# A change to a kernel

A Trainium2 kernel in raw Bass for eight cores. Each change is traced through the code before it is run; then its result is given, and at the end why.

## The inputs

The reference program's inputs, by name, type and shape, before any split over the cores:

~~~text
L0_attn_hidden_states: float32 [4, 4096, 1024]
L0_attn_Wqkv_kernel: float32 [1024, 3072]
L0_attn_Wqkv_bias: float32 [3072]
L0_attn_Wo_kernel: float32 [1024, 1024]
L0_attn_Wo_bias: float32 [1024]
L0_attn_rope_cache: float32 [256, 32, 2]
L0_ffn_W_r: float32 [1024, 1024]
L0_ffn_W_k: float32 [1024, 1024]
L0_ffn_W_v: float32 [1024, 1024]
L0_ffn_mu_r: float32 [1024]
L0_ffn_mu_k: float32 [1024]
~~~

## The kernel

This version passes the check below. Parts that the changes do not touch are left out, as marked.

~~~python
import numpy as np
import ml_dtypes
import concourse.bass as bass
import concourse.mybir as mybir
from concourse.bass_utils import run_bass_kernel_spmd
from contextlib import ExitStack
F32 = mybir.dt.float32
F16 = mybir.dt.float16
BF16 = mybir.dt.bfloat16
AF = mybir.ActivationFunctionType
ALU = mybir.AluOpType
AX = mybir.AxisListType
AP = bass.AP
NH, HD, DM = 16, 64, 1024
NT = 18
FIRST, LAST = 2, 17
GROUPS = {1: [[0, 1], [2, 3, 4, 5], [6, 7, 8, 9], [10, 11, 12, 13], [14, 15, 16, 17]],
          3: [[2, 3], [4, 5, 6, 7], [8, 9, 10, 11], [12, 13, 14, 15], [16, 17]]}
BLOCKS = {1: ["k0", "r0", "k1", "v0", "r1", "v1", "k2", "r2", "v2", "k3", "r3", "v3", "k4", "r4", "v4"],
          3: ["k0", "r0", "v0", "k1", "r1", "v1", "k2", "r2", "v2", "k3", "r3", "v3", "k4", "r4", "v4"]}
# ... lines 21 to 27 stand in the diff
        n, kn = 0, {"k": 0, "r": 0, "v": 0}
        for b in BLOCKS[st]:
            kind, g = b[0], int(b[1:])
            subs = range(8) if kind == "k" else [(i, js) for i in range(len(GROUPS[st][g])) for js in range(2)]
            for s in subs:
                order[st, kind, g, s] = n
                kind_no[st, kind, g, s] = kn[kind]
                n += 1
                kn[kind] += 1
        for kind in "krv":
            kind_no[st, kind, "all"] = kn[kind]
    return order, kind_no
UN, UK = units_of_ffn()
ORDER_KIND = {st: [None] * sum(1 for key in UN if key[0] == st) for st in GROUPS}
for _key, _n in UN.items():
    ORDER_KIND[_key[0]][_n] = (_key[1], UK[_key])
LN_LIST = [(1, t) for t in range(NT)] + [(2, t) for t in range(8)] + [(2, "H")] + [(2, t) for t in range(8, NT)]
LN_LIST += [(3, t) for t in range(FIRST, LAST + 1)]
LN = {key: n for n, key in enumerate(LN_LIST)}
PE_TRANSPOSED = 6
def tp_of(key):
# ... lines 49 to 55 stand in the diff
    count, at = [0] * 8, {}
    for ph, t in plan:
        count[slot(ph, t)] += 16
        at[ph, t] = count[slot(ph, t)]
    return at
BY_POOL = [(2, t) for t in range(NT)] + [(3, t) for t in range(FIRST, FIRST + 8)]
LD = slot_counts([(1, t) for t in range(NT)] + [(3, t) for t in range(FIRST + 8, LAST + 1)])
LD.update(slot_counts(BY_POOL))
STO = slot_counts([(1, t) for t in range(NT)] + [(3, t) for t in range(FIRST, LAST + 1)])
STO.update(slot_counts([(2, t) for t in range(FIRST, LAST + 1)]))
# ... lines 66 to 70 left out
def units_of_step(t):
# ... lines 72 to 79 left out
    if 1 <= t - 4 <= LAST:
# ... lines 81 to 84 left out
U2, EA, EO = {}, {}, {}
U2_LIST = []
for _t in range(STEPS):
    for _u in units_of_step(_t):
        if _u is not None:
            key = (_t,) + _u
            U2[key] = len(U2_LIST)
            U2_LIST.append(key)
            if _u[0] in "bo":
                EO[key] = len(EO) + 1
            else:
                EA[key] = len(EA) + 1
def kv_slot(t):
# ... lines 98 to 108 stand in the diff
    wqkvb_d = dt("wqkvb", [1, 3 * DM], F32, kind="ExternalInput").ap()
    bvt_d = dt("bvt", [128, 8], F32, kind="ExternalInput").ap()
    wo_d = dt("wo", [DM, DM], F32, kind="ExternalInput").ap()
    wob_d = dt("wob", [1, DM], F32, kind="ExternalInput").ap()
    wr_d = dt("wr", [DM, DM], F32, kind="ExternalInput").ap()
    wk_d = dt("wk", [DM, DM], F32, kind="ExternalInput").ap()
    wv_d = dt("wv", [DM, DM], F32, kind="ExternalInput").ap()
    mu_d = dt("mu", [128, 16], F32, kind="ExternalInput").ap()
    cs_d = dt("cs", [128, 2, 3, 64], F32, kind="ExternalInput").ap()
    ident_d = dt("identx", [128, 128], F16, kind="ExternalInput").ap()
    gates_d = dt("gates", [128, 3, 256], BF16, kind="ExternalInput").ap()
    bsel_d = dt("bsel", [128, 1], F32, kind="ExternalInput").ap()
# ... lines 121 to 130 stand in the diff
    gates_sb = sb("gates_sb", [128, 3, 256], BF16)
    mu_sb = sb("mu_sb", [128, 16], F32)
    negmu = sb("negmu", [128, 16], F32)
    bsel_sb = sb("bsel_sb", [128, 1], F32)
# ... lines 135 to 140 stand in the diff
    kq = sb("kq", [128, NT + 1, 2], F32)
    cb = sb("cb", [128, NT], F32)
    cbt = sb("cbt", [128, 2], F32)
    nrm = sb("nrm", [128, NH], F32)
# ... lines 145 to 162 stand in the diff
    with ExitStack() as s2:
        for n, s, d in ATT_TILES:
            att[n] = s2.enter_context(nc.sbuf_tensor(n, s, d))
    pj = st.enter_context(nc.psum_tensor("pj", [128, 2, 512], F32))
    pv = st.enter_context(nc.psum_tensor("pv", [128, 2, 512], F32))
    sc = st.enter_context(nc.psum_tensor("sc", [128, 2, 1024], F32))
    def bank(st_, n):
        b = (n + (2 if st_ == 3 else 0)) % 8
        if b < 2:
            return pj[:, b, :]
# ... lines 173 to 179 stand in the diff
        names += [f"{n}_{stg}" for n in ("pc", "mxk", "mxr", "mk", "mr", "mv", "ek", "er", "sq", "ev", "rd")]
    names += ["mu", "ea", "eo", "kb", "qb", "rk", "rq", "sqk", "sqq", "one", "kn", "qn", "nw", "nr", "kq", "cb", "zero",
# ... lines 182 to 198 stand in the diff
            s = n % 4
            g.wait_ge(S["stt"], n + 1)
# ... lines 201 to 224 stand in the diff
        for gr in (2, 3, 4):
# ... lines 226 to 237 stand in the diff
            g.wait_ge(S[sto_sem(1, t)], STO[1, t])
            load(2, t)
        for t in range(2):
            rstd(LN[2, t])
# ... lines 242 to 251 stand in the diff
            g.wait_ge(S[sto_sem(1, t)], STO[1, t])
            load(2, t)
        def stabiliser(i):
            a, b, c = window(i)
            g.wait_ge(S["kq"], i + 2)
            step(g.tensor_scalar(cbt[:, 0:1], kq[:, a, 0:1], kq[:, b, 0:1], kq[:, c, 0:1], ALU.max, ALU.max))
            g.wait_ge(S["pl"], own[0])
            step(g.tensor_tensor(cbt[:, 1:2], cbt[:, 0:1], kq[:, i + 1, 1:2], ALU.mult))
            g.wait_ge(S["pl"], own[0])
# ... lines 261 to 271 stand in the diff
            if FIRST <= t - 5 <= LAST:
                j = t - 5
                g.wait_ge(S["eo"], EO[t - 1, "o", 1])
# ... lines 275 to 281 stand in the diff
            if t == 18:
                for u in (2, 3):
                    rstd(LN[3, u])
            if t == 19:
                for u in (4, 5):
                    rstd(LN[3, u])
            if 1 <= t - 2 <= LAST:
                stabiliser(t - 2)
            if 10 <= t + 3 < NT:
                g.wait_ge(S[sto_sem(2, t - 5)], STO[2, t - 5])
                load(2, t + 3)
            if t >= 15:
                g.wait_ge(S[sto_sem(2, t - 5)], STO[2, t - 5])
                g.wait_ge(S[sto_sem(2, t - 13)], STO[2, t - 13])
                load(3, t - 13)
            if t == 6:
# ... lines 298 to 314 stand in the diff
        g.wait_ge(S[sto_sem(2, 9)], STO[2, 9])
# ... lines 316 to 324 stand in the diff
            src = x0_d if ph == 1 else xscr
            y.dma_start(xtile(ph, t), src[t * 128:(t + 1) * 128, :]).then_inc(S[ld_sem(ph, t)], 16)
        def ffn_transpose(stg, t):
            p = next(i for i, pr in enumerate(PAIRS[stg]) if t in pr[1])
            o = 16 + 128 * PAIRS[stg][p][1].index(t)
            y.wait_ge(S["ap"], LN[stg, t] + 1)
            if p >= 2:
                y.wait_ge(S[f"mxr_{stg}"], p - 1)
                y.wait_ge(S[f"pc_{stg}"], p)
            y.dma_start(lnf[:, p % 2, :, o:o + 128], ln_tm[:, LN[stg, t] % 2, :], transpose=True
                        ).then_inc(S[tp_of((stg, t))[0]], 16)
        def ffn_store(stg, t):
            g = next(i for i, tl in enumerate(GROUPS[stg]) if t in tl)
            y.wait_ge(S[f"rd_{stg}"], UK[stg, "v", g, (GROUPS[stg][g].index(t), 1)] + 1)
            dst = xscr[t * 128:(t + 1) * 128, :] if stg == 1 else out_d[(t - FIRST) * 128:(t - FIRST + 1) * 128, :]
            y.dma_start(dst, xtile(stg, t)).then_inc(S[sto_sem(stg, t)], 16)
# ... lines 341 to 345 left out
        def ffn_sync(stg):
            for g in range(len(GROUPS[stg])):
                for t in GROUPS[stg][g]:
                    ffn_store(stg, t)
                for t in GROUPS[stg][g]:
                    if t + 8 <= LAST:
# ... lines 352 to 355 left out
                if stg == 1 and g == 3:
                    for t in range(2):
                        y.wait_ge(S["ap"], LN[2, t] + 1)
                        if t == 0:
                            y.wait_ge(S["mxr_1"], len(PAIRS[1]))
                        y.dma_start(att["ln2fm"][:, t % 2, :, :], ln_tm[:, LN[2, t] % 2, :], transpose=True
                                    ).then_inc(S[tp_of((2, t))[0]], 16)
        ffn_sync(1)
        for t in range(STEPS):
            if 1 <= t <= NT + 1:
# ... lines 366 to 368 left out
                y.dma_start(nall[:, :, :], AP(nscr.tensor, 256 * (t - 1), [[0, 128], [2, 128], [1, 2]])
                            ).then_inc(S["nr"], 16)
            if t >= 1 and t + 1 < NT:
                y.wait_ge(S["ap"], LN[2, t + 1] + 1)
                y.wait_ge(S["mu"], U2[t - 1, "v", 1] + 1)
                y.dma_start(att["ln2fm"][:, (t + 1) % 2, :, :], ln_tm[:, LN[2, t + 1] % 2, :], transpose=True
                            ).then_inc(S[tp_of((2, t + 1))[0]], 16)
# ... lines 376 to 384 stand in the diff
                if t >= 5:
                    y.wait_ge(S["score"], 8 * (t - 4))
                if t == 0:
                    y.wait_ge(S["mu"], 1)
                y.dma_start(att["kT"][:, kv_slot(t), :, :], att["krot"][:, :], transpose=True).then_inc(S["tk"], 16)
            if 1 <= t < NT:
                y.wait_ge(S["rq"], t)
                if t >= 5:
                    y.wait_ge(S["score"], 8 * (t - 4))
                y.dma_start(att["qT"][:, t % 4, :, :], att["qrot"][:, :], transpose=True).then_inc(S["tq"], 16)
            if t <= NT:
                y.wait_ge(S["kn"], min(t + 1, NT))
                if t >= 2:
                    y.wait_ge(S["qn"], t - 1)
                y.dma_start(nscr[t:t + 1, :].rearrange("a (p b) -> (a p) b", b=2), knq[:, t, :]
# ... lines 400 to 407 stand in the diff
                        y.wait_ge(S["tk"], 16 * NT)
                        y.wait_ge(S["tq"], 16 * (NT - 1))
                        y.wait_ge(S["mu"], U2[LAST, "v", 1] + 1)
                    ffn_transpose(3, u)
        for t in (6, 7):
            ffn_transpose(3, t)
        ffn_sync(3)
        for t in range(LAST - 7, LAST + 1):
            y.wait_ge(S[sto_sem(3, t)], STO[3, t])
    def transposed(a, t):
        p = t // 2
        a.wait_ge(S["tpe"], t + 1)
# ... lines 420 to 422 left out
        a.activation(lnf[:, p % 2, :, 16 + 128 * (t % 2):144 + 128 * (t % 2)],
                     sc[:, t % 2, :].rearrange("p (c n) -> p c n", c=8), AF.Copy).then_inc(S["tev"], 1)
    def ffn_act(a, stg):
        for b in BLOCKS[stg]:
            kind, g = b[0], int(b[1:])
# ... lines 428 to 431 left out
            if stg == 1 and b == "r0":
                for t in range(4, PE_TRANSPOSED):
                    transposed(a, t)
            if kind == "k":
                kf = kfb[g % 2]
                for j in range(8):
# ... lines 438 to 442 left out
                    a.activation(kf[:, j, 0:n], bank(stg, UN[stg, "k", g, j])[:, 0:n], AF.Relu
# ... lines 444 to 447 left out
                                     ).then_inc(S[f"sq_{stg}"], 1)
                a.wait_ge(S[f"ek_{stg}"], UK[stg, "k", g, 7] + 1)
                a.activation(kf[:, 6:8, 0:n], kf[:, 6:8, 0:n], AF.Square).then_inc(S[f"sq_{stg}"], 1)
            elif kind == "r":
                for i in range(len(GROUPS[stg][g])):
                    for js in range(2):
                        a.wait_ge(S[f"mr_{stg}"], UK[stg, "r", g, (i, js)] + 1)
# ... lines 455 to 461 stand in the diff
            a.dma_start(xtile(1, t), x0_d[t * 128:(t + 1) * 128, :]).then_inc(S[ld_sem(1, t)], 16)
        load(0)
        load(1)
        a.dma_start(ident[:, :], ident_d).then_inc(S["idn"], 16)
        load(2)
        load(3)
        for o, i in ((mu_sb[:, :], mu_d), (bsel_sb[:, :], bsel_d), (gates_sb[:, :, :], gates_d)):
            a.dma_start(o, i).then_inc(S["cst"], 16)
        a.dma_start(t_sb[:, 0, 0:384], cs_d.rearrange("p a b d -> p (a b d)")).then_inc(S["cst"], 16)
        for t in range(4, 8):
            load(t)
        ffn_act(a, 1)
        for t in range(STEPS):
            i = t - 3
            for n in range(8):
                if 1 <= i <= LAST:
                    p = 8 * (i - 1) + n
# ... lines 479 to 487 stand in the diff
                u = un[n] if n < len(un) else None
                if u is not None and u[0] in "kqv":
                    name, js = u
                    key = (t, name, js)
                    src = pj[:, U2[key] % 2, :]
                    a.wait_ge(S["mu"], U2[key] + 1)
                    if name == "k":
# ... lines 495 to 497 left out
                        dst = att["k_tm"][:, 512 * js:512 * (js + 1)]
                    elif name == "q":
# ... lines 500 to 502 left out
                        dst = att["q_tm"][:, 512 * js:512 * (js + 1)]
                    else:
                        if t == 0:
                            a.wait_ge(S["zero"], 1)
                        if t >= 5:
                            a.wait_ge(S["pvd"], 8 * (t - 4))
                        dst = AP(att["vaug"], kv_slot(t) * NH * 65 + 65 * 8 * js, [[6 * NH * 65, 128], [65, 8], [1, 64]])
                    a.activation(dst, src, AF.Copy).then_inc(S["ea"], 1)
                if n == 3 and t < NT:
# ... lines 512 to 514 left out
                    a.activation(att["sqn"][:, :], att["k_tm"][:, :], AF.Square).then_inc(S["sqk"], 1)
                if n == 5 and 1 <= t < NT:
                    a.wait_ge(S["qb"], t)
                    a.wait_ge(S["kn"], t + 1)
                    a.activation(att["sqn"][:, :], att["q_tm"][:, :], AF.Square).then_inc(S["sqq"], 1)
# ... lines 520 to 524 left out
    def stats(v, key):
        n = LN[key]
        ph, t = key
        if t == "H":
# ... lines 529 to 537 left out
    def apply(v, key):
        n = LN[key]
        x = xtile(2, 1) if key[1] == "H" else xtile(*key)
        v.wait_ge(S["rs"], n + 1)
        if n >= 2:
            sem, val = tp_of(LN_LIST[n - 2])
            v.wait_ge(S[sem], val)
        v.tensor_scalar(ln_tm[:, n % 2, :], x, mv[:, n % 4, 0:1], mv[:, n % 4, 3:4], ALU.subtract, ALU.mult
                        ).then_inc(S["ap"], 1)
    def mix_delta(v, stg, p):
        g, tl, o = PAIRS[stg][p]
        b = p % 2
        col = AP(lnf, b * 8 * 272 + 15, [[2 * 8 * 272, 128], [272, 8], [1, 1]])
        end = AP(lnf, (1 - b) * 8 * 272 + 271, [[2 * 8 * 272, 128], [272, 8], [1, 1]])
        for t in tl:
            sem, val = tp_of((stg, t))
            v.wait_ge(S[sem], val)
        if stg == 1 and p == 0:
            v.memset(col, 0.0).then_inc(S["pc_1"], 1)
        elif stg == 3 and p == 0:
            v.wait_ge(S["hc"], 1)
            v.tensor_copy(col, AP(hcol, 0, [[8, 128], [1, 8], [1, 1]])).then_inc(S["pc_3"], 1)
        elif tl[0] == FIRST:
            v.wait_ge(S["cst"], 64)
            v.tensor_scalar(col, end, bsel_sb[:, 0:1], None, ALU.mult).then_inc(S[f"pc_{stg}"], 1)
        else:
            v.tensor_copy(col, end).then_inc(S[f"pc_{stg}"], 1)
        v.wait_ge(S[f"pc_{stg}"], p + 1)
        step(v.tensor_tensor(d_fm[:, :, :], lnf[:, b, :, 16:272], lnf[:, b, :, 15:271], ALU.subtract))
# ... lines 567 to 573 stand in the diff
            if g >= 2:
                last = 7 if which == "k" else (len(GROUPS[stg][g - 2]) - 1, 1)
                v.wait_ge(S[f"m{which}_{stg}"], UK[stg, which, g - 2, last] + 1)
        for c in range(lo, hi):
            inst = v.scalar_tensor_tensor(dst[:, c, o:o + 256], d_fm[:, c, :], negmu[:, moff + c:moff + c + 1],
                                          lnf[:, b, c, 16:272], ALU.mult, ALU.add)
        if hi == 8:
            inst.then_inc(S[f"mx{which}_{stg}"], 1)
# ... lines 582 to 590 left out
    def v_block(v, stg, g):
        n = len(GROUPS[stg][g])
        def residual(i, js):
            u = UK[stg, "v", g, (i, js)]
            x = xtile(stg, GROUPS[stg][g][i])[:, 512 * js:512 * (js + 1)]
            v.wait_ge(S[f"ev_{stg}"], u + 1)
            v.scalar_tensor_tensor(x, t_sb[:, u % 2, :], 0.25, x, ALU.mult, ALU.add).then_inc(S[f"rd_{stg}"], 1)
        before = None
        for i in range(n):
            for js in range(2):
                u = UK[stg, "v", g, (i, js)]
                v.wait_ge(S[f"er_{stg}"], UK[stg, "r", g, (i, js)] + 1)
# ... lines 603 to 609 stand in the diff
                    residual(*before)
                before = (i, js)
        residual(*before)
    def ffn_groups(v, stg):
        G = GROUPS[stg]
        for g in range(len(G)):
            v_block(v, stg, g)
# ... lines 617 to 624 left out
    def vector_program(v):
# ... lines 626 to 633 left out
        v.wait_ge(S["cst"], 64)
        step(v.tensor_scalar(negmu[:, :], mu_sb[:, :], 1.0, None, ALU.subtract))
        v.tensor_copy(rt[:, 0, :, :], AP(t_sb, 0, [[1024, 128], [64, 3], [1, 64]]))
        v.tensor_scalar(rt[:, 1, :, 0:32], AP(t_sb, 192, [[1024, 128], [64, 3], [1, 32]]), -1.0, None, ALU.mult)
        step(v.tensor_copy(rt[:, 1, :, 32:64], AP(t_sb, 224, [[1024, 128], [64, 3], [1, 32]])))
        mix(v, 1, 0)
        norm_pair(v, 1, 4, 5)
        mix(v, 1, 1)
        mix(v, 1, 2)
        ffn_groups(v, 1)
        v.wait_ge(S["mr_1"], UK[1, "r", "all"])
        v.wait_ge(S["mk_1"], UK[1, "k", "all"])
        v.memset(att["bo16"][:, :], 0.0)
        v.memset(AP(att["vaug"], 64, [[6 * NH * 65, 128], [65, 6 * NH], [1, 1]]), 1.0).then_inc(S["zero"], 1)
# ... lines 648 to 654 stand in the diff
        def norm(i, r):
            q = 4 * (i - 1) + r
            src = lambda off, w: AP(pv, (q % 2) * 512 + off, [[1024, 128], [65, 4], [1, w]])
            v.wait_ge(S["pvd"], 8 * (i - 1) + 2 * r + 2)
            step(v.tensor_scalar(zs[:, 0, :], src(64, 1), 1e-30, None, ALU.max))
            v.wait_ge(S["dve"], own[0])
            step(v.reciprocal(zs[:, 1, :], zs[:, 0, :]))
# ... lines 662 to 664 left out
            v.tensor_tensor(AP(att["attn_tm"], (i % 2) * DM + 256 * r, [[2 * DM, 128], [64, 4], [1, 64]]), src(0, 64),
                            AP(zs, 4, [[8, 128], [1, 4], [0, 64]]), ALU.mult).then_inc(S["nm"], 1)
        heads = lambda tl, off: AP(tl, off, [[DM, 128], [128, 8], [64, 2], [1, 64]])
        swapped = lambda tl: AP(tl, 32, [[DM, 128], [64, 16], [-32, 2], [1, 32]])
        halves = lambda tl: AP(tl, 0, [[DM, 128], [64, 16], [32, 2], [1, 32]])
        def rope_products(t, src):
            par = 2 if t == 1 else t % 2
            step(v.tensor_tensor(heads(att["t1"], 0), heads(src, 0),
                                 AP(rt, par * 64, [[384, 128], [0, 8], [0, 2], [1, 64]]), ALU.mult))
            step(v.tensor_tensor(halves(att["t2"]), swapped(src),
                                 AP(rt, 192 + par * 64, [[384, 128], [0, 16], [32, 2], [1, 32]]), ALU.mult))
        def k_bias(t):
            v.wait_ge(S["ea"], EA[t, "k", 1])
            if t == 0:
                v.wait_ge(S["gb"], 16)
            v.tensor_tensor(att["k_tm"][:, :], att["k_tm"][:, :], att["bqk"][:, DM:2 * DM], ALU.add
                            ).then_inc(S["kb"], 1)
        def k_rope_a(t):
            v.wait_ge(S["kb"], t + 1)
            rope_products(t, att["k_tm"])
        def k_rope_b(t):
# ... lines 686 to 688 left out
            v.tensor_tensor(att["krot"][:, :], att["t1"][:, :], att["t2"][:, :], ALU.add).then_inc(S["rk"], 1)
        def q_bias(t):
            v.wait_ge(S["ea"], EA[t, "q", 1])
            v.tensor_tensor(att["q_tm"][:, :], att["q_tm"][:, :], att["bqk"][:, 0:DM], ALU.add
                            ).then_inc(S["qb"], 1)
        def q_rope_a(t):
            v.wait_ge(S["qb"], t)
            rope_products(t, att["q_tm"])
        def q_rope_b(t):
# ... lines 698 to 700 left out
            v.tensor_tensor(att["qrot"][:, :], att["t1"][:, :], att["t2"][:, :], ALU.add).then_inc(S["rq"], 1)
        def max_norm(src, dst, sem, ready, val):
            v.wait_ge(S[ready], val)
            step(v.tensor_reduce(nrm[:, :], src[:, :].rearrange("p (h d) -> p h d", h=NH), AX.X, ALU.add))
            v.wait_ge(S["dve"], own[0])
            v.tensor_reduce(dst, nrm[:, :], AX.X, ALU.max).then_inc(S[sem], 1)
        def spread_norms(t):
            v.wait_ge(S["nr"], 16 * (t + 1))
            v.tensor_reduce(kq[:, t, :], nall[:, :, :].rearrange("p k b -> p b k"), AX.X, ALU.max
                            ).then_inc(S["kq"], 1)
        def out_half(t, js):
            h = slice(512 * js, 512 * (js + 1))
# ... lines 713 to 719 stand in the diff
                v.wait_ge(S["mu"], U2[t, "o", js] + 1)
                v.tensor_tensor(x, pj[:, U2[t, "o", js] % 2, :], x, ALU.add).then_inc(S["eo"], 1)
        def attended(i):
# ... lines 723 to 729 stand in the diff
                norm(i - 1, 2)
            if t >= 1 and t + 1 < NT:
                stats(v, (2, t + 1))
            if attended(i):
                gate(i, 1)
            if t >= 1 and t + 1 < NT:
                apply(v, (2, t + 1))
# ... lines 737 to 765 left out
            if t < NT:
                max_norm(att["sqn"], knq[:, t, 0:1], "kn", "sqk", t + 1)
# ... lines 768 to 779 left out
                mix_part(v, 3, 0, "k", 0, 4)
            if t == 20:
                mix_delta(v, 3, 1)
            if attended(i):
                gate(i, 6)
                norm(i, 1)
            if 1 <= t < NT:
# ... lines 787 to 807 stand in the diff
        mix(v, 3, 2)
        ffn_groups(v, 3)
    def transpose(t, i):
        t.wait_ge(S["ap"], i + 1)
        if i == 0:
            t.wait_ge(S["idn"], 16)
        if i >= 2:
            t.wait_ge(S["tev"], i - 1)
        for c in range(8):
            last = t.matmul(sc[:, i % 2, 128 * c:128 * (c + 1)], ln_tm[:, i % 2, 128 * c:128 * (c + 1)], ident[:, :],
# ... lines 818 to 829 stand in the diff
                    transpose(t, i)
            if stg == 1 and b == "r0":
                t.wait_ge(S["ek_1"], 8)
                for i in range(4, PE_TRANSPOSED):
                    transpose(t, i)
            for s in subs:
                u = UN[stg, kind, g, s]
                first = s in (0, (0, 0))
                if kind == "k" and first:
                    t.wait_ge(S[f"mxk_{stg}"], PAIRS_TO[stg][g])
                if kind == "r" and first:
                    t.wait_ge(S[f"mxr_{stg}"], PAIRS_TO[stg][g])
                if kind == "v" and first:
                    t.wait_ge(S[f"sq_{stg}"], 4 * (g + 1))
                if g == 0 and stg == 1 and kind == "k" and s in (0, 4):
                    t.wait_ge(S["wk0" if s == 0 else "wk1"], 16)
                if g == 0 and stg == 1 and kind == "r" and s in ((0, 0), (0, 1)):
# ... lines 847 to 854 stand in the diff
                    t.wait_ge(S["tev"], PE_TRANSPOSED)
                if u >= 8:
                    kind8, no8 = ORDER_KIND[stg][u - 8]
                    t.wait_ge(S[f"e{kind8}_{stg}"], no8 + 1)
                elif stg == 3:
                    t.wait_ge(S["exp"], 8 * LAST)
                    t.wait_ge(S["nm"], 4 * LAST)
                    if u >= 6:
                        t.wait_ge(S["eo"], EO[21, "o", u - 6])
# ... lines 864 to 876 stand in the diff
        ffn_pe(t, 1)
        def scores(i, n):
            p = 8 * (i - 1) + n
            if n == 0:
                t.wait_ge(S["tk"], 16 * min(i + 2, NT))
                t.wait_ge(S["tq"], 16 * i)
            if p >= 2:
                t.wait_ge(S["exp"], p - 1)
            for ci, w in enumerate(window(i)):
                for e in range(2):
                    h = slice(64 * e, 64 * e + 64)
                    last = t.matmul(sc[:, p % 2, 512 * e + 128 * ci:512 * e + 128 * (ci + 1)],
                                    att["kT"][h, kv_slot(w), n, :], att["qT"][h, i % 4, n, :], start=True, stop=True)
            last.then_inc(S["score"], 1)
        def values(i, n):
            p = 8 * (i - 1) + n
            q = p // 2
            t.wait_ge(S["gate"], p + 1)
            if n == 0:
                t.wait_ge(S["ea"], EA[min(i + 1, LAST), "v", 1])
            if n % 2 == 0 and q >= 2:
                t.wait_ge(S["nm"], q - 1)
            for e in range(2):
# ... lines 900 to 906 stand in the diff
        def unit(s, name, js):
# ... lines 908 to 914 stand in the diff
                sem, val = tp_of((2, s))
                t.wait_ge(S[sem], val)
            if name == "b" and js == 0:
                t.wait_ge(S["wo"], 128)
                t.wait_ge(S["gc"], 32)
            if name == "o" and js == 0:
# ... lines 921 to 924 left out
                t.wait_ge(S["ev_1"], UK[1, "v", "all"])
            elif U2_LIST[u - 2][1] in "bo":
                t.wait_ge(S["eo"], EO[U2_LIST[u - 2]])
            else:
                t.wait_ge(S["ea"], EA[U2_LIST[u - 2]])
            ps = pj[:, u % 2, :]
# ... lines 931 to 946 stand in the diff
            un = units_of_step(s)
            for n in range(8):
                if 1 <= s - 3 <= LAST:
                    scores(s - 3, n)
                if n < len(un) and un[n] is not None:
                    unit(s, *un[n])
                p = 8 * (s - 4) + n - 2
                if 0 <= p < 8 * LAST:
# ... lines 955 to 974 left out
def host_prep(inputs):
# ... lines 976 to 978 left out
    wo = np.ascontiguousarray(inputs["L0_attn_Wo_kernel"], dtype=np.float32)
# ... lines 980 to 983 left out
    wv = np.ascontiguousarray(inputs["L0_ffn_W_v"], dtype=np.float32).T.copy()
# ... lines 985 to 992 left out
    mu = np.concatenate([mu_r.reshape(8, 128).T, mu_k.reshape(8, 128).T], axis=1).copy()
# ... lines 994 to 999 left out
    first = np.concatenate([np.zeros_like(gA), gC], axis=1)
    last = np.concatenate([gA, np.zeros_like(gC)], axis=1)
    in_maps = []
    for core in range(8):
        b, h = core // 2, core % 2
        xs = np.zeros((NT * 128, DM), np.float32)
# ... lines 1006 to 1011 left out
        g1 = first if h == 0 else interior
        g2 = interior if h == 0 else last
# ... lines 1014 to 1018 left out
        in_maps.append(dict(
            x0=xs, wqkv=wqkv_p, wqkvb=wqkvb_p, bvt=bvt, wo=wo, wob=wob[None, :].copy(),
            wr=wr, wk=wk, wv=wv, mu=mu, cs=cs, identx=np.eye(128, dtype=np.float16), gates=np.ascontiguousarray(gates), bsel=bsel))
    return in_maps
_NC_CACHE = None
def kernel(**inputs):
# ... lines 1025 to 1029 left out
    out = np.empty((4, 4096, DM), np.float32)
    for core in range(8):
# ... lines 1032 to 1034 left out
~~~

## The check

Each version is built for the chip and then run in the instruction-level simulator with its race detector on. The run must end, and the outputs must be finite and agree with the reference within bounds. A version can fail by a data race, a semaphore race, a deadlock, NaN or inf, wrong values, a read of memory that it has not written, or a refusal by the build. The simulator fills memory that was never written with NaN and refuses most reads of bytes that still belong to an earlier tile.

## Change 1, to the kernel above

~~~diff
--- before.py
+++ after.py
@@ -21,7 +21,6 @@
 PAIRS = {st: [(g, tl[2 * i:2 * i + 2], 256 * i) for g, tl in enumerate(GROUPS[st]) for i in range(len(tl) // 2)]
          for st in GROUPS}
 PAIRS_TO = {st: [sum(1 for p in PAIRS[st] if p[0] <= g) for g in range(len(GROUPS[st]))] for st in GROUPS}
-XPAR = {1: 0, 3: 1}
 def units_of_ffn():
     order, kind_no = {}, {}
     for st in GROUPS:
@@ -49,7 +48,10 @@
     n = LN[key]
     if n < PE_TRANSPOSED:
         return "tev", n + 1
-    return f"tp{n % 2}", 16 * ((n - PE_TRANSPOSED) // 2 + 1)
+    if key == (2, "H"):
+        return "hw", 16
+    before = sum(1 for m in range(PE_TRANSPOSED, n + 1) if m % 2 == n % 2 and LN_LIST[m] != (2, "H"))
+    return f"tp{n % 2}", 16 * before
 def slot(ph, t):
     return t % 8 if ph == 1 else (t + 2) % 8
 def slot_counts(plan):
@@ -98,11 +100,8 @@
     return 5 if t == 1 else t % 5
 def window(i):
     return [0, 1, 2] if i == 1 else [i - 1, i, i + 1 if i < LAST else 1]
-SLOT_R, SLOT_K, SLOT_V, SLOT_Q2, SLOT_K2 = 0, 1, 2, 3, 4
-SLOT_V2, SLOT_O2 = SLOT_K, SLOT_R
-SLOTS = {1: dict(k=SLOT_K, r=SLOT_R, v=SLOT_V), 3: dict(k=SLOT_K2, r=SLOT_Q2, v=SLOT_V)}
 def build_nc():
-    nc = bass.Bass("TRN2", target_bir_lowering=False)
+    nc = bass.Bass("TRN2", target_bir_lowering=False, dynamic_dma_scratch_size=4096)
     dt = nc.dram_tensor
     x0_d = dt("x0", [NT * 128, DM], F32, kind="ExternalInput").ap()
     wqkv_d = dt("wqkv", [DM, 3 * DM], F32, kind="ExternalInput").ap()
@@ -121,10 +120,23 @@
     out_d = dt("out", [16 * 128, DM], F32, kind="ExternalOutput").ap()
     xscr = dt("xscr", [NT * 128, DM], F32).ap()
     nscr = dt("nscr", [NT + 1, 256], F32).ap()
+    hscr = dt("hscr", [1, DM], F16).ap()
     st = ExitStack()
     sb = lambda n, s, d: st.enter_context(nc.sbuf_tensor(n, s, d))
     xs_sb = sb("xs_sb", [128, 8, DM], F32)
-    w_sb = sb("w_sb", [128, 5, 8, DM], F16)
+    wk_sb = sb("wk_sb", [128, 8, DM], F16)
+    wr_sb = sb("wr_sb", [128, 8, DM], F16)
+    wv_sb = sb("wv_sb", [128, 8, DM], F16)
+    def shared(name, others):
+        with ExitStack() as s0:
+            tiles = [s0.enter_context(nc.sbuf_tensor(*o)) for o in others]
+        return [sb(name, [128, 8, DM], F16)] + tiles
+    wo_sb, th1 = shared("wo_sb", [("th1", [128, 4, DM], F32)])
+    wq_sb, th3 = shared("wq_sb", [("th3", [128, 4, DM], F32)])
+    wka_sb, xk30, xr30 = shared("wka_sb", [("xk30", [128, 8, 512], F16), ("xr30", [128, 8, 512], F16)])
+    wva_sb, xk31, xr31 = shared("wva_sb", [("xk31", [128, 8, 512], F16), ("xr31", [128, 8, 512], F16)])
+    FFN_W = dict(k=wk_sb, r=wr_sb, v=wv_sb)
+    ATT_W = dict(q=wq_sb, k=wka_sb, v=wva_sb, o=wo_sb)
     ln_tm = sb("ln_tm", [128, 2, DM], F16)
     ident = sb("ident", [128, 128], F16)
     row0 = sb("row0", [128, 128], F16)
@@ -135,6 +147,7 @@
     bns = sb("bns", [128, 2, 12], F32)
     mv = sb("mv", [128, 4, 4], F32)
     consts = sb("consts", [128, 2], F32)
+    hraw = sb("hraw", [128, 8], F16)
     hcol = sb("hcol", [128, 8], F16)
     knq = sb("knq", [128, NT + 1, 2], F32)
     nall = sb("nall", [128, 128, 2], F32)
@@ -145,18 +158,16 @@
     zs = sb("zs", [128, 2, 4], F32)
     rt = sb("rt", [128, 2, 3, 64], F16)
     ffn, att = {}, {}
-    FFN_TILES = [("lnf", [128, 2, 8, 272], F16), ("d_fm", [128, 8, 256], F16),
-                 ("xk1", [128, 8, 512], F16), ("xr1", [128, 8, 512], F16),
-                 ("kf1", [128, 8, 512], F16), ("xk0", [128, 8, 512], F16), ("xr0", [128, 8, 512], F16),
-                 ("kf0", [128, 8, 512], F16), ("th", [128, 4, DM], F32), ("t_sb", [128, 2, 512], F32)]
-    ATT_TILES = [("ln2fm", [128, 2, 8, 128], F16), ("k_tm", [128, DM], F16), ("q_tm", [128, DM], F16),
-                 ("krot", [128, DM], F16), ("qrot", [128, DM], F16), ("padB", [128, DM], F16), ("t1", [128, DM], F16),
-                 ("t2", [128, DM], F16), ("sqn", [128, DM], BF16),
-                 ("bqk", [128, 2 * DM], F16), ("hfm", [128, 8, 128], F16), ("padA", [128, 1280], F16),
+    FFN_TILES = [("lnf", [128, 2, 8, 272], F16), ("d_fm", [128, 8, 256], F16), ("t_sb", [128, 2, 512], F32),
+                 ("kf0", [128, 8, 512], F16), ("kf1", [128, 8, 512], F16),
+                 ("xk0", [128, 8, 512], F16), ("xr0", [128, 8, 512], F16),
+                 ("xk1", [128, 8, 512], F16), ("xr1", [128, 8, 512], F16)]
+    ATT_TILES = [("ln2fm", [128, 2, 8, 128], F16), ("bqk", [128, 2 * DM], F16), ("k_tm", [128, DM], F16),
+                 ("q_tm", [128, DM], F16), ("krot", [128, DM], F16), ("qrot", [128, DM], F16), ("t1", [128, DM], F16),
+                 ("t2", [128, DM], F16), ("sqn", [128, DM], BF16), ("attn_tm", [128, 2, DM], F16),
+                 ("probs", [128, 3, 768], BF16), ("attnfm", [128, 8, 128], F16), ("qT", [128, 4, 8, 128], F16),
                  ("kT", [128, 6, 8, 128], F16), ("vaug", [128, 6, NH * 65], F16),
-                 ("qT", [128, 4, 8, 128], F16), ("padC", [128, 4096], F16), ("probs", [128, 4, 768], BF16),
-                 ("attn_tm", [128, 2, DM], F16), ("attnfm", [128, 2, 8, 128], F16),
-                 ("bo_in", [1, DM], F16), ("bvt_sb", [128, 8], F16), ("bo16", [128, DM], F16)]
+                 ("bvt_sb", [128, 8], F16), ("bo16", [128, DM], F16)]
     with ExitStack() as s1:
         for n, s, d in FFN_TILES:
             ffn[n] = s1.enter_context(nc.sbuf_tensor(n, s, d))
@@ -173,7 +184,7 @@
         if b < 4:
             return pv[:, b - 2, :]
         return sc[:, (b - 4) // 2, 512 * (b % 2):512 * (b % 2) + 512]
-    names = ["cst", "idn", "wk0", "wk1", "wr0", "wr1", "wv", "wq", "wka", "wva", "wo", "w3k", "w3r", "gb", "gc", "tpe", "tev",
+    names = ["cst", "idn", "wk0", "wk1", "wr0", "wr1", "wv", "wq", "wka", "wva", "wo", "hw", "hr", "gb", "gc", "tpe", "tev",
              "tp0", "tp1", "stt", "rs", "ap", "dve", "pl", "pre", "hc"]
     names += [f"{n}{i}" for n in ("ld", "sto", "ldg", "stg") for i in range(8)]
     for stg in (1, 3):
@@ -182,17 +193,19 @@
               "tk", "tq", "ta", "score", "exp", "gate", "pvd", "nm"]
     S = {n: st.enter_context(nc.semaphore(n)) for n in names}
     xtile = lambda ph, t: xs_sb[:, slot(ph, t), :]
-    xkb = [ffn["xk0"], ffn["xk1"]]
-    xrb = [ffn["xr0"], ffn["xr1"]]
+    xkb = {1: [ffn["xk0"], ffn["xk1"]], 3: [xk30, xk31]}
+    xrb = {1: [ffn["xr0"], ffn["xr1"]], 3: [xr30, xr31]}
+    thb = {1: th1, 3: th3}
     kfb = [ffn["kf0"], ffn["kf1"]]
-    lnf, d_fm, th, t_sb = ffn["lnf"], ffn["d_fm"], ffn["th"], ffn["t_sb"]
+    lnf, d_fm, t_sb = ffn["lnf"], ffn["d_fm"], ffn["t_sb"]
+    bo_in = att["attn_tm"][0:1, 0, :]
     def gpsimd_program(g):
         own = [0]
         def step(inst):
             own[0] += 1
             return inst.then_inc(S["pl"], 1)
-        def weights(sl, src, cols, sem, lo=0, n=DM):
-            g.dma_start(w_sb[:, sl, :, lo:lo + n],
+        def weights(dst, src, cols, sem, lo=0, n=DM):
+            g.dma_start(dst[:, :, lo:lo + n],
                         AP(src.tensor, cols + lo, [[src.shape[1], 128], [128 * src.shape[1], 8], [1, n]])
                         ).then_inc(S[sem], 16)
         def rstd(n):
@@ -201,24 +214,24 @@
             step(g.tensor_scalar(mv[:, s, 2:3], mv[:, s, 1:2], 1e-5, None, ALU.add))
             g.wait_ge(S["pl"], own[0])
             g.tensor_tensor(mv[:, s, 3:4], mv[:, s, 2:3], consts[:, 0:1], ALU.pow).then_inc(S["rs"], 1)
-        def chunk(sl, src, cols, c, sem):
-            g.dma_start(w_sb[:, sl, c, :], AP(src.tensor, c * 128 * src.shape[1] + cols, [[src.shape[1], 128], [1, DM]])
+        def chunk(dst, src, cols, c, sem):
+            g.dma_start(dst[:, c, :], AP(src.tensor, c * 128 * src.shape[1] + cols, [[src.shape[1], 128], [1, DM]])
                         ).then_inc(S[sem], 16)
         def load(ph, t):
             src = xscr[t * 128:(t + 1) * 128, :]
             g.dma_start(xtile(ph, t), src).then_inc(S[ld_sem(ph, t)], 16)
         g.wait_ge(S["ld0"], 16)
         g.wait_ge(S["ld1"], 16)
-        weights(SLOT_K, wk_d, 0, "wk0", 0, 512)
+        weights(wk_sb, wk_d, 0, "wk0", 0, 512)
         g.wait_ge(S["pre"], 1)
         for n in range(2):
             rstd(n)
-        weights(SLOT_K, wk_d, 0, "wk1", 512, 512)
-        weights(SLOT_R, wr_d, 0, "wr0", 0, 512)
-        weights(SLOT_R, wr_d, 0, "wr1", 512, 512)
+        weights(wk_sb, wk_d, 0, "wk1", 512, 512)
         for n in range(2, 4):
             rstd(n)
-        weights(SLOT_V, wv_d, 0, "wv")
+        weights(wr_sb, wr_d, 0, "wr0", 0, 512)
+        weights(wr_sb, wr_d, 0, "wr1", 512, 512)
+        weights(wv_sb, wv_d, 0, "wv")
         for n in range(4, 6):
             rstd(n)
         done = 0
@@ -226,12 +239,14 @@
             for t in GROUPS[1][gr]:
                 rstd(LN[1, t])
             g.wait_ge(S["pc_1"], PAIRS_TO[1][gr])
-            upto = {2: 5, 3: 10, 4: 16}[gr]
+            upto = {2: 8, 3: 16, 4: 24}[gr]
             for c in range(done, upto):
                 if c < 8:
-                    chunk(SLOT_K2, wqkv_d, DM, c, "wka")
+                    chunk(wka_sb, wqkv_d, DM, c, "wka")
+                elif c < 16:
+                    chunk(wva_sb, wqkv_d, 2 * DM, c - 8, "wva")
                 else:
-                    chunk(SLOT_Q2, wqkv_d, 0, c - 8, "wq")
+                    chunk(wq_sb, wqkv_d, 0, c - 16, "wq")
             done = upto
         for t in range(4):
             g.wait_ge(S[sto_sem(1, t + 10)], STO[1, t + 10])
@@ -242,10 +257,9 @@
         g.wait_ge(S["mxr_1"], len(PAIRS[1]))
         g.dma_start(att["bqk"][:, :], AP(wqkvb_d.tensor, 0, [[0, 128], [1, 2 * DM]])).then_inc(S["gb"], 16)
         g.wait_ge(S["mk_1"], UK[1, "k", "all"])
-        weights(SLOT_V2, wqkv_d, 2 * DM, "wva")
         g.wait_ge(S["mr_1"], UK[1, "r", "all"])
         g.wait_ge(S["rd_1"], UK[1, "v", "all"])
-        g.dma_start(att["bo_in"][:, :], wob_d).then_inc(S["gc"], 16)
+        g.dma_start(bo_in, wob_d).then_inc(S["gc"], 16)
         g.dma_start(att["bvt_sb"][:, :], bvt_d).then_inc(S["gc"], 16)
         for t in range(4, 8):
             g.wait_ge(S[sto_sem(1, t + 10)], STO[1, t + 10])
@@ -261,11 +275,6 @@
             step(g.tensor_tensor(cbt[:, 0:1], cbt[:, 1:2], consts[:, 1:2], ALU.pow))
             g.wait_ge(S["pl"], own[0])
             g.tensor_scalar(cb[:, i:i + 1], cbt[:, 0:1], -0.125, None, ALU.mult).then_inc(S["cb"], 1)
-        def w3_chunk(c):
-            if c < 8:
-                chunk(SLOT_K2, wk_d, 0, c, "w3k")
-            else:
-                chunk(SLOT_Q2, wr_d, 0, c - 8, "w3r")
         for t in range(STEPS):
             if t >= 1 and t + 1 < NT:
                 rstd(LN[2, t + 1])
@@ -275,7 +284,7 @@
                 g.dma_start(xscr[j * 128:(j + 1) * 128, :], xtile(2, j)).then_inc(S[sto_sem(2, j)], 16)
             if t < 4:
                 for c in (2 * t, 2 * t + 1):
-                    chunk(SLOT_O2, wo_d, 0, c, "wo")
+                    chunk(wo_sb, wo_d, 0, c, "wo")
             if t == 4:
                 g.wait_ge(S["ap"], LN[2, 0] + 1)
                 load(2, 8)
@@ -298,17 +307,6 @@
                 rstd(LN[2, "H"])
                 g.wait_ge(S["ap"], LN[2, "H"] + 1)
                 load(2, 9)
-            if t == LAST:
-                g.wait_ge(S["mu"], U2[LAST, "q", 1] + 1)
-                for c in range(2):
-                    w3_chunk(c)
-            if t in (18, 19, 20):
-                for m in range(4):
-                    g.wait_ge(S["score"], 8 * (t - 4) + 2 * m + 2)
-                    w3_chunk(2 + 4 * (t - 18) + m)
-            if t == 21:
-                for c in (14, 15):
-                    w3_chunk(c)
         g.wait_ge(S["eo"], EO[21, "o", 1])
         g.dma_start(xscr[LAST * 128:(LAST + 1) * 128, :], xtile(2, LAST)).then_inc(S[sto_sem(2, LAST)], 16)
         g.wait_ge(S[sto_sem(2, LAST)], STO[2, LAST])
@@ -316,9 +314,9 @@
         load(3, 9)
         for u in range(6, LAST + 1):
             rstd(LN[3, u])
-        for sn in ("wk0", "wk1", "wr0", "wr1", "wv", "wva"):
+        for sn in ("wk0", "wk1", "wr0", "wr1", "wv"):
             g.wait_ge(S[sn], 16)
-        for sn in ("wq", "wka", "wo", "w3k", "w3r"):
+        for sn in ("wq", "wka", "wva", "wo"):
             g.wait_ge(S[sn], 128)
     def sync_program(y):
         def load(ph, t):
@@ -376,9 +374,9 @@
             if 1 <= t - 4 <= LAST:
                 i = t - 4
                 y.wait_ge(S["nm"], 4 * i)
-                if i >= 3:
-                    y.wait_ge(S["mu"], U2[i + 2, "o", 1] + 1)
-                y.dma_start(att["attnfm"][:, i % 2, :, :], att["attn_tm"][:, i % 2, :], transpose=True
+                if i >= 2:
+                    y.wait_ge(S["mu"], U2[i + 3, "o", 1] + 1)
+                y.dma_start(att["attnfm"][:, :, :], att["attn_tm"][:, i % 2, :], transpose=True
                             ).then_inc(S["ta"], 16)
             if t < NT:
                 y.wait_ge(S["rk"], t + 1)
@@ -400,8 +398,11 @@
                             ).then_inc(S["nw"], 16)
             if t == 6:
                 y.wait_ge(S["ap"], LN[2, "H"] + 1)
-                y.dma_start(att["hfm"][:, :, :], ln_tm[:, LN[2, "H"] % 2, :], transpose=True
-                            ).then_inc(S[tp_of((2, "H"))[0]], 16)
+                y.dma_start(hscr, ln_tm[127:128, LN[2, "H"] % 2, :]).then_inc(S["hw"], 16)
+            if t == 7:
+                y.wait_ge(S["hw"], 16)
+                y.dma_start(hraw[:, :], AP(hscr.tensor, 0, [[1, 128], [128, 8]]), allow_slow_non_contiguous=True
+                            ).then_inc(S["hr"], 16)
             if t in (18, 19):
                 for u in ((2, 3) if t == 18 else (4, 5)):
                     if u == 2:
@@ -455,7 +456,7 @@
                         if g >= 1 and i == 0 and js == 0:
                             m = len(GROUPS[stg][g - 1]) - 1
                             a.wait_ge(S[f"ev_{stg}"], UK[stg, "v", g - 1, (m, 1)] + 1)
-                        a.activation(th[:, i, 512 * js:512 * (js + 1)], bank(stg, UN[stg, "r", g, (i, js)]),
+                        a.activation(thb[stg][:, i, 512 * js:512 * (js + 1)], bank(stg, UN[stg, "r", g, (i, js)]),
                                      AF.Tanh, scale=0.5).then_inc(S[f"er_{stg}"], 1)
     def scalar_program(a):
         def load(t):
@@ -479,9 +480,9 @@
                     a.wait_ge(S["score"], p + 1)
                     if n == 0:
                         a.wait_ge(S["cb"], i)
-                    if p >= 4:
-                        a.wait_ge(S["pvd"], p - 3)
-                    a.activation(att["probs"][:, p % 4, :].rearrange("p (e k) -> p e k", e=2),
+                    if p >= 3:
+                        a.wait_ge(S["pvd"], p - 2)
+                    a.activation(att["probs"][:, p % 3, :].rearrange("p (e k) -> p e k", e=2),
                                  AP(sc, (p % 2) * 1024, [[2048, 128], [512, 2], [1, 384]]), AF.Exp,
                                  bias=cb[:, i:i + 1], scale=0.125).then_inc(S["exp"], 1)
                 un = units_of_step(t)
@@ -567,7 +568,7 @@
     def mix_part(v, stg, p, which, lo, hi):
         g, tl, o = PAIRS[stg][p]
         b = p % 2
-        dst = (xkb if which == "k" else xrb)[(g + XPAR[stg]) % 2]
+        dst = (xkb if which == "k" else xrb)[stg][g % 2]
         moff = 8 if which == "k" else 0
         if lo == 0:
             v.wait_ge(S["dve"], own[0])
@@ -603,7 +604,7 @@
                 v.wait_ge(S[f"mv_{stg}"], u + 1)
                 if u >= 2:
                     v.wait_ge(S[f"rd_{stg}"], u - 1)
-                v.scalar_tensor_tensor(t_sb[:, u % 2, :], th[:, i, 512 * js:512 * (js + 1)], 1.0,
+                v.scalar_tensor_tensor(t_sb[:, u % 2, :], thb[stg][:, i, 512 * js:512 * (js + 1)], 1.0,
                                        bank(stg, UN[stg, "v", g, (i, js)]), ALU.add, ALU.mult
                                        ).then_inc(S[f"ev_{stg}"], 1)
                 if before is not None:
@@ -648,7 +649,7 @@
         def gate(i, n):
             p = 8 * (i - 1) + n
             gi = 1 if i == FIRST else (2 if i == LAST else 0)
-            edge = AP(att["probs"], (p % 4) * 768, [[4 * 768, 128], [256, 2], [384, 2], [1, 128]])
+            edge = AP(att["probs"], (p % 3) * 768, [[3 * 768, 128], [256, 2], [384, 2], [1, 128]])
             msk = AP(gates_sb, gi * 256, [[768, 128], [128, 2], [0, 2], [1, 128]])
             v.wait_ge(S["exp"], p + 1)
             v.tensor_tensor(edge, edge, msk, ALU.mult).then_inc(S["gate"], 1)
@@ -713,7 +714,7 @@
             if t == 4:
                 v.wait_ge(S["gc"], 32)
                 v.wait_ge(S["mu"], U2[t, "b", js] + 1)
-                v.tensor_tensor(att["bo16"][0:1, h], pj[0:1, U2[t, "b", js] % 2, :], att["bo_in"][:, h], ALU.add
+                v.tensor_tensor(att["bo16"][0:1, h], pj[0:1, U2[t, "b", js] % 2, :], bo_in[:, h], ALU.add
                                 ).then_inc(S["eo"], 1)
             elif 1 <= t - 4 <= LAST:
                 x = xtile(2, t - 4)[:, h]
@@ -723,7 +724,6 @@
             return 1 <= i <= LAST
         for t in range(STEPS):
             i = t - 3
-            out_half(t - 1, 1)
             if attended(i):
                 gate(i, 0)
             if attended(i - 1):
@@ -787,21 +787,20 @@
                 q_rope_b(t)
             if t == 19:
                 mix_part(v, 3, 0, "k", 4, 8)
+            out_half(t, 0)
             if attended(i):
                 gate(i, 7)
             if 1 <= t < NT:
                 max_norm(att["sqn"], knq[:, t + 1, 1:2], "qn", "sqq", t)
-            out_half(t, 0)
+            out_half(t, 1)
             if t == 6:
                 stats(v, (2, "H"))
                 apply(v, (2, "H"))
-            if t == 7:
-                sem, val = tp_of((2, "H"))
-                v.wait_ge(S[sem], val)
+            if t == 9:
+                v.wait_ge(S["hr"], 16)
                 v.tensor_scalar(AP(hcol, 0, [[8, 128], [1, 8], [1, 1]]),
-                                AP(att["hfm"], 127, [[8 * 128, 128], [128, 8], [1, 1]]),
+                                AP(hraw, 0, [[8, 128], [1, 8], [1, 1]]),
                                 bsel_sb[:, 0:1], None, ALU.mult).then_inc(S["hc"], 1)
-        out_half(21, 1)
         mix_part(v, 3, 1, "k", 0, 8)
         norm_pair(v, 3, 6, 7)
         mix_part(v, 3, 1, "r", 0, 8)
@@ -818,12 +817,10 @@
                             start=True, stop=True)
         last.then_inc(S["tpe"], 1)
     def ffn_pe(t, stg):
-        W = SLOTS[stg]
         for b in BLOCKS[stg]:
             kind, g = b[0], int(b[1:])
             tl = GROUPS[stg][g]
             n = 128 * len(tl)
-            xp = (g + XPAR[stg]) % 2
             subs = range(8) if kind == "k" else [(i, js) for i in range(len(tl)) for js in range(2)]
             if stg == 1 and b == "k0":
                 for i in range(4):
@@ -847,8 +844,6 @@
                     t.wait_ge(S["wr0" if s == (0, 0) else "wr1"], 16)
                 if g == 0 and stg == 1 and kind == "v" and first:
                     t.wait_ge(S["wv"], 16)
-                if g == 0 and stg == 3 and kind in "kr" and first:
-                    t.wait_ge(S["w3k" if kind == "k" else "w3r"], 128)
                 if stg == 1 and 4 <= u < 8:
                     t.wait_ge(S["tev"], 4)
                 if stg == 1 and 12 <= u < 16:
@@ -864,13 +859,13 @@
                 ps = bank(stg, u)
                 for c in range(8):
                     if kind == "k":
-                        last = t.matmul(ps[:, 0:n], w_sb[:, W["k"], c, 128 * s:128 * (s + 1)], xkb[xp][:, c, 0:n],
+                        last = t.matmul(ps[:, 0:n], wk_sb[:, c, 128 * s:128 * (s + 1)], xkb[stg][g % 2][:, c, 0:n],
                                         start=(c == 0), stop=(c == 7))
                     else:
                         i, js = s
-                        src = xrb[xp] if kind == "r" else kfb[g % 2]
+                        src = xrb[stg][g % 2] if kind == "r" else kfb[g % 2]
                         last = t.matmul(ps, src[:, c, 128 * i:128 * (i + 1)],
-                                        w_sb[:, W[kind], c, 512 * js:512 * (js + 1)],
+                                        FFN_W[kind][:, c, 512 * js:512 * (js + 1)],
                                         start=(c == 0), stop=(c == 7))
                 last.then_inc(S[f"m{kind}_{stg}"], 1)
     def tensor_program(t):
@@ -900,7 +895,7 @@
                 h = 2 * n + e
                 for ci, w in enumerate(window(i)):
                     last = t.matmul(pv[:, q % 2, 65 * (h % 4):65 * (h % 4) + 65],
-                                    att["probs"][:, p % 4, 384 * e + 128 * ci:384 * e + 128 * (ci + 1)],
+                                    att["probs"][:, p % 3, 384 * e + 128 * ci:384 * e + 128 * (ci + 1)],
                                     att["vaug"][:, kv_slot(w), 65 * h:65 * h + 65],
                                     start=(ci == 0), stop=(ci == 2))
             last.then_inc(S["pvd"], 1)
@@ -908,7 +903,7 @@
             key = (s, name, js)
             u = U2[key]
             if s == 0 and js == 0:
-                t.wait_ge(S["wka" if name == "k" else "wva"], 128 if name == "k" else 16)
+                t.wait_ge(S["wka" if name == "k" else "wva"], 128)
             if s == 1 and name == "q" and js == 0:
                 t.wait_ge(S["wq"], 128)
             if name == "k" and js == 0:
@@ -931,16 +926,15 @@
             for c in range(8):
                 cols = slice(512 * js, 512 * (js + 1))
                 if name == "b":
-                    last = t.matmul(ps[0:1, :], att["bvt_sb"][:, c:c + 1], w_sb[:, SLOT_O2, c, cols],
+                    last = t.matmul(ps[0:1, :], att["bvt_sb"][:, c:c + 1], wo_sb[:, c, cols],
                                     start=(c == 0), stop=(c == 7))
                 elif name == "o":
                     if c == 0:
                         t.matmul(ps, row0[:, :], att["bo16"][:, cols], start=True, stop=False)
-                    last = t.matmul(ps, att["attnfm"][:, (s - 4) % 2, c, :], w_sb[:, SLOT_O2, c, cols],
+                    last = t.matmul(ps, att["attnfm"][:, c, :], wo_sb[:, c, cols],
                                     start=False, stop=(c == 7))
                 else:
-                    sl = {"k": SLOT_K2, "q": SLOT_Q2, "v": SLOT_V2}[name]
-                    last = t.matmul(ps, att["ln2fm"][:, s % 2, c, :], w_sb[:, sl, c, cols],
+                    last = t.matmul(ps, att["ln2fm"][:, s % 2, c, :], ATT_W[name][:, c, cols],
                                     start=(c == 0), stop=(c == 7))
             last.then_inc(S["mu"], 1)
         for s in range(STEPS):
~~~

### Trace

1. Inventory, in diff order.
   - `XPAR` goes. `tp_of` gives key (2,"H") its own semaphore `hw` and leaves it out of the tp0/tp1 counts.
   - `SLOT_*` go, and the DMA scratch becomes 4096.
   - `w_sb` (5 slots) becomes seven weight tiles. Four of them share bytes with `th1`, `th3`, `xk30/xr30` and `xk31/xr31`.
   - `hscr`, `hraw` and `hr` are new. FFN_TILES and ATT_TILES are re-laid, `probs` has 3 slots, `attnfm` 1, and `bo_in` lives in `attn_tm`.
   - Pool: `wka`, `wva`, `wq` load in stage 1, two `rstd` calls move up, the w3 reloads vanish.
   - Sync: new `attnfm` wait, and the H row goes through DRAM. ACT: `pvd` wait p-2, `thb`. DVE: `out_half` moves, `hcol` at t 9. PE: new weight names, w3 waits gone.

2. Space, in bytes per partition. `xs_sb` is 32768 and seven weights are 114688, giving 147456. `ln_tm` 4096, `ident` and `row0` 512, `gates_sb` 1536: 153600. The small tiles are 64+64+4+96+64+8+16+16+152+1024+152+72+8+64+32+768 = 2604: 156204. The FFN set is 8704+4096+4096+6*8192 = 66048. The ATT set is 4096+4096+7*2048+4096+4608+2048+8192+12288+12480+16+2048 = 68304, the larger. The total is 224508; 32-byte rounding adds 164, so 224672. With 224 KiB active less a 4096 scratch the room is about 225,100, and about 450 remain. The Trainium skill's SBUF page puts the usual reserve at 16 KiB. The old total, near 212350, sat under about 208 KiB in the same manner, so the reserve appears to be what the argument sets; that reading is not printed. The widest Pool load, `wv`, has 1024 rows, about 64 descriptors per engine; 4096*16/16/16 gives 256 per ring.

3. Overlay offsets. FFN: lnf 0, d_fm 8704, t_sb 12800, kf0 16896, kf1 25088, xk0 33280, xr0 41472, xk1 49664, xr1 57856 to 66048. ATT: ln2fm 0, bqk 4096, k_tm 8192, q_tm 10240, krot 12288, qrot 14336, t1 16384, t2 18432, sqn 20480, attn_tm 22528, probs 26624, attnfm 31232, qT 33280, kT 41472, vaug 53760, bvt_sb 66240, bo16 66272.

4. Stage 1 into attention. `ln2fm` and `bqk` fall on lnf; both writers wait `mxr_1` at `len(PAIRS[1])`. `k_tm` falls on lnf's tail and d_fm; ACT's write needs `mu`, PE needs the ln2fm transpose, and that one waited `mxr_1`. `krot`, `qrot` fall on t_sb, whose readers are DVE, as is the writer, which first waits its own `kb`. t1, t2, sqn fall on kf0: DVE has waited every `mv_1`. qT, kT, vaug fall on xk/xr: DVE waits all `mr_1` and `mk_1` before the vaug memset, and the transposes follow `rk`/`rq`. Ordered.

5. Is `bo_in` (attn_tm buffer 0, partition 0) overwritten too soon? Pool loads it after `g.wait_ge(S["rd_1"], UK[1, "v", "all"])`, so kf0 is dead. DVE reads it in `out_half(4, 0)` and `out_half(4, 1)`, both at t 4. `norm(1, r)` writes buffer 1; `norm(2, r)`, the first on buffer 0, comes at t 5 on the same engine, behind that engine's own wait on `dve`.

6. Attention into stage 3. The lnf transposes at t 18 follow waits on `tk` 288, `tq` 272 and `mu` of (17,"v",1). Buffer 1 reaches 8704 and touches k_tm: ACT's last Square of it precedes `kn` 18, awaited by sync at t 17. d_fm falls on q_tm, read last for `sqq` 17, which DVE waits at t 17. kf0 in group 0 uses columns 0 to 255, so chunk 7 ends at 24576, inside attn_tm buffer 0, transposed for i 16; PE's later `o` units depend on those transposes, and ACT waits `mk_3`. The exact `ta` wait is left out, but the last `attnfm` read and this write are separated by PE order and `mk_3`. kf1 covers the tail of attn_tm buffer 1, transposed for i 17 and closed in the same way, and probs and attnfm, both read earlier by PE, whose matmuls finish in order.

7. Weight overlays. `th1` lies on wo: the wo chunks follow `rd_1` at its total, after the last `ev_1`. xk30 lies on wka, and the g 0 mix has no direct PE wait. Is the last k matmul (step 17) done? `k_bias(17)` waits `EA[17, "k", 1]`, which ACT raised after `mu`; DVE then goes on to the mix. xk31 lies on wva: `mix_delta(v, 3, 1)` waits tp semaphores of transposes issued after sync's `mu` wait for (17,"v",1). `th3` lies on wq: ACT writes after `mr_3`, later in PE order than any q unit. wk, wr, wv are never overwritten, so dropping the w3 waits exposes nothing.

8. Loads. `upto` 8, 16, 24 gives eight chunks each to `wka`, `wva`, `wq`; PE waits 128 on each, matching 8*16.

9. H row. LN of H is 18+8 = 26. `apply` of n 28, (2,9), waits `hw` 16, when the DMA has read ln_tm buffer 0. tp0 now passes from n 24 to n 28; H's apply waited n 24, so two tp0 increments are never in flight together. Sync at t 7 waits `hw` before reading hscr; `AP(hscr.tensor, 0, [[1, 128], [128, 8]])` gives hraw[p,c] = row[128c+p], the old hfm[p,c,127]. DVE at t 9 waits `hr` 16. hcol is first used in stage 3, behind `hc`.

10. probs ring of 3: exp p reuses slot p-3 and waits `pvd` p-2, meaning values 0..p-3 are finished. PE runs scores p with values p-2, and scores p+2 needs exp p, needing values p-3, issued a slot before scores p. No cycle. Both address strides say 3*768.

11. attnfm single: at i, sync waits `U2[i + 3, "o", 1] + 1`. Step i+3 is where i-1 is consumed; i 2 gives step 5, the first with `o`. PE step i+3 does not need sync's step i+4 transpose.

12. `out_half` moved: can DVE stall PE? `out_half(t, 0)` stands before `gate(i, 7)`. PE runs values lagging by two, so slot 7 uses gate 5 and gates 6, 7 are needed in the next step. `scores(i, 7)` needs exp local 5, which needs values local 2. Gates 0 to 6 precede. `nm` for i-1, on which `o` hangs through `ta`, comes from norms of i-1; the first printed, `norm(i - 1, 2)`, is early in the step, the fourth is in unprinted lines. The loop reaches t 21, so the removed trailing `out_half(21, 1)` is covered.

13. Forecast. No fault was found. The riskiest new accesses are the stage 3 mixes into wka, closed by `v.wait_ge(S["ea"], EA[t, "k", 1])`, and the space margin of about 450 bytes, which rests on the scratch argument. A pass is expected; a build refusal over space or a cycle through unprinted unit order is the residue.

Verdict before the run: it passes the check (chance of passing: 82 in 100).

### Result

The version passed the check.

## Why change 1 passed

A near version failed with a data race:

~~~text
RaceCondition: Single-core race (core 0)
WRITE(bqk) without proper synchronization with prior op WRITE(kf0) which is Activation instruction #97, but this WRITE is only synchronized with Activation instructions through #95. The current op is SDMA packets on SWDGE queue 0 (qPoolDynamic) engines 0,1,2,3,4,5,6,7,8,9,10,11,12,13,14,15 (#33 on engine 0).
Prior Instruction I-8145 : ACT Activation out=[dt.float16@kf0_set+512:[[4096, 128], [1, 512]]] in=[dt.float32@pj_set+512:[[1024, 128], [1, 512]], 0, 1, 0] func=ActivationFunctionType.Relu  update:S[ek_1]++1
[cut]
~~~

From that version to this one:

~~~diff
--- before.py
+++ after.py
@@ -163,11 +163,9 @@
                  ("xk0", [128, 8, 512], F16), ("xr0", [128, 8, 512], F16),
                  ("xk1", [128, 8, 512], F16), ("xr1", [128, 8, 512], F16)]
-    ATT_TILES = [("ln2fm", [128, 2, 8, 128], F16), ("k_tm", [128, DM], F16), ("q_tm", [128, DM], F16),
-                 ("krot", [128, DM], F16), ("qrot", [128, DM], F16), ("t1", [128, DM], F16),
-                 ("t2", [128, DM], F16), ("sqn", [128, DM], BF16),
-                 ("bqk", [128, 2 * DM], F16),
+    ATT_TILES = [("ln2fm", [128, 2, 8, 128], F16), ("bqk", [128, 2 * DM], F16), ("k_tm", [128, DM], F16),
+                 ("q_tm", [128, DM], F16), ("krot", [128, DM], F16), ("qrot", [128, DM], F16), ("t1", [128, DM], F16),
+                 ("t2", [128, DM], F16), ("sqn", [128, DM], BF16), ("attn_tm", [128, 2, DM], F16),
+                 ("probs", [128, 3, 768], BF16), ("attnfm", [128, 8, 128], F16), ("qT", [128, 4, 8, 128], F16),
                  ("kT", [128, 6, 8, 128], F16), ("vaug", [128, 6, NH * 65], F16),
-                 ("qT", [128, 4, 8, 128], F16), ("probs", [128, 3, 768], BF16),
-                 ("attn_tm", [128, 2, DM], F16), ("attnfm", [128, 8, 128], F16),
                  ("bvt_sb", [128, 8], F16), ("bo16", [128, DM], F16)]
     with ExitStack() as s1:
~~~

The easiest place to break was the new address of `bqk`. Pool's load of it waits `g.wait_ge(S["mxr_1"], len(PAIRS[1]))`, which says the last `r` mix is done. It says nothing of ACT's writes to `kf0` for group 4.

The passing layout puts `bqk` second, at bytes 4096 to 8192 of the overlay, inside `lnf` (0 to 8704). `lnf` is read by the mixes, so that wait fits it, given that `mxr_1` follows the pair's `k` mix; the order inside `mix` is left out.

The near version put `bqk` after `sqn`, at 18432 to 22528, inside `kf0` (16896 to 25088). ACT still writes `kf0` in `k4`, whose matmuls wait for the `k` mixes (`mxk_1`). The message names the pair: a `bqk` write unordered with a Relu into `kf0_set+512` that updates `ek_1`, which is chunk j = 1, likely of group 4.

Both instructions stood in the starting kernel. There `bqk` sat at 20480, over `xk1` and `xr1`, away from `kf0`. Pool's waits on `STO[1, t + 10]` cover tiles 10 to 13, group 3, the last users of those buffers.

The rule comes from the code and the message: where a wait is what orders the new tile's write, it must cover the last access, by every engine, to the bytes the overlay names.

On a chip. No chip run of this version is shown, and a pass in the simulator leaves that open.

The trace in hindsight. The forecast was right. Step 4 decided it: `bqk` on `lnf`, closed by `mxr_1`.

Step 10 is false in "Both address strides say 3*768": one AP carries that stride, the other uses are `p % 3` indices.

Step 4 is incomplete: "krot, qrot fall on t_sb" omits that `krot` starts at 12288, 512 bytes inside `d_fm`; "t1, t2, sqn fall on kf0" omits that `t1` starts at 16384, 512 bytes inside `t_sb`. DVE's wait on its own `kb` in `k_rope_a` covers both.

Step 13 named other accesses as riskiest.

Guesses or left-out lines: the scratch reserve and ring count in step 2, ACT's `mk_3` wait in step 6, the fourth norm in step 12. The result settles the space doubt and the possible cycle for the checker.

To carry over. When tiles of two phases share bytes and their order in the list changes, recompute each tile's byte range and check that the waits or drains ahead of each writer, not only the first, cover the last access, by every engine, to the old tiles under it.
